# A change to a kernel

A Trainium2 kernel in Tile for eight cores. Each change is traced through the code before it is run; then its result is given, and at the end why.

## The inputs

From the reference program:

~~~python
kernel_name = 'mk_sandwich_d1_jaxref_r8_2d8a92'
~~~

The reference program's inputs, by name, type and shape, before any split over the cores:

~~~text
L0_attn_x: bfloat16 [2, 1024, 128]
L0_attn_w_in: bfloat16 [384, 128]
L0_attn_kernel_offsets: bfloat16 [16, 16]
L0_attn_kernel_amplitudes: bfloat16 [16, 16]
L0_attn_kernel_sharpness: bfloat16 [16, 16]
L0_ffn_ln1_w: bfloat16 [128]
L0_ffn_ln1_b: bfloat16 [128]
L0_ffn_w_qkv: bfloat16 [128, 384]
L0_ffn_w_proj: bfloat16 [128, 128]
L0_ffn_ln2_w: bfloat16 [128]
L0_ffn_ln2_b: bfloat16 [128]
L0_ffn_gate_w: bfloat16 [128, 8]
L0_ffn_gate_b: bfloat16 [8]
L0_ffn_w1: bfloat16 [8, 128, 512]
L0_ffn_w2: bfloat16 [8, 512, 128]
~~~

## The kernel

This version passes the check below.

~~~python
import numpy as np
import ml_dtypes
import concourse.bass as bass
from concourse import mybir
from contextlib import ExitStack
F32 = mybir.dt.float32
BF = mybir.dt.bfloat16
U32 = mybir.dt.uint32
ACT = mybir.ActivationFunctionType
ALU = mybir.AluOpType
H, L, B = 16, 1024, 2
EPS = 1e-5
SC = 1.0 / np.sqrt(8.0)
NE, HID = 8, 512
NREL = 1152
WLEN = 136
THRESH = 2048
GROUPS = [list(range(8))]
def input_shard_spec():
    return {}
def _bf_table():
    t = np.zeros((128, 128 + 128), np.float32)
    t[:, 0:128] = np.eye(128)
    t[:, 128:256] = np.eye(128)[::-1]
    return t.astype(ml_dtypes.bfloat16)
def _f32_table():
    t = np.zeros((128, 128 + 8 + 8 + 2 + 16), np.float32)
    p = np.arange(128)
    t[:, 0:128] = np.eye(128)
    t[p, 128 + p // 16] = 1.0
    t[:, 136:144] = np.arange(8)[None, :]
    t[p, 146 + p // 8] = 1.0
    t[:, 144] = (p // 8) % 2 == 0
    t[:, 145] = (p // 8) % 2 == 1
    return t
def kernel(tc, ins, outs):
    nc = tc.nc
    ins = {k: v[tuple(slice(None) for _ in v.shape)] for k, v in ins.items()}
    x = ins["L0_attn_x"]
    out = outs[0]
    with ExitStack() as es:
        const = es.enter_context(tc.tile_pool(name="const", bufs=1))
        esw = es.enter_context(ExitStack())
        sm = esw.enter_context(tc.tile_pool(name="sm", bufs=3))
        wk = esw.enter_context(tc.tile_pool(name="wk", bufs=2))
        esp = es.enter_context(ExitStack())
        dr = es.enter_context(tc.tile_pool(name="dr", bufs=1, space=bass.MemoryType.DRAM))
        psO = esp.enter_context(tc.tile_pool(name="psO", bufs=2, space=bass.MemoryType.PSUM))
        psM = esp.enter_context(tc.tile_pool(name="psM", bufs=2, space=bass.MemoryType.PSUM))
        ess = es.enter_context(ExitStack())
        pp = ess.enter_context(tc.tile_pool(name="pp", bufs=16))
        psS = ess.enter_context(tc.tile_pool(name="psS", bufs=2, space=bass.MemoryType.PSUM))
        psT = []
        es.enter_context(tc.manual_schedule(engines={mybir.EngineType.PE, mybir.EngineType.Activation, mybir.EngineType.DVE}))
        pid_sp = nc.sync.partition_id()
        pid_act = nc.scalar.partition_id()
        pid_pool = nc.gpsimd.partition_id()
        xa0 = const.tile([128, 8, 128], BF, name="xa0")
        xq = [const.tile([128, 128], BF, name=f"xq{b}") for b in range(B)]
        xk1 = const.tile([128, 128], BF, name="xk1")
        ctab = const.tile([128, 256], BF, name="ctab")
        ftab = const.tile([128, 162], F32, name="ftab")
        win = const.tile([128, 3, 128], BF, name="win")
        kp3 = const.tile([128, 3, 2], BF, name="kp3")
        wqkv = const.tile([128, 384], BF, name="wqkv")
        wproj = const.tile([128, 128], BF, name="wproj")
        gw = const.tile([128, 8], BF, name="gw")
        w1 = const.tile([128, NE, HID], BF, name="w1")
        w2 = const.tile([128, 4, NE, 128], BF, name="w2")
        ln1 = const.tile([128, 2], BF, name="ln1")
        ln2 = const.tile([128, 2], BF, name="ln2")
        ln2w = const.tile([128, 128], BF, name="ln2w")
        ln2b = const.tile([128, 128], BF, name="ln2b")
        gb = const.tile([128, 8], BF, name="gb")
        btab = nc.inline_tensor(_bf_table(), name="btabd")
        ftabd = nc.inline_tensor(_f32_table(), name="ftabd")
        def load_kp(i, n):
            with nc.allow_non_contiguous_dma(reason="tiny"):
                nc.sync.dma_start(out=kp3[:, i, :], in_=ins[f"L0_attn_kernel_{n}"].flatten().rearrange("(g p) -> p g", p=128))
        load_kp(0, "offsets")
        load_kp(1, "sharpness")
        nc.scalar.dma_start(out=xq[0][:], in_=x[0, bass.ds(pid_act * 128, 128), :])
        nc.sync.dma_start(out=xa0[:], in_=x[0].rearrange("(p k) d -> p k d", k=8))
        nc.sync.dma_start(out=ctab[:], in_=btab[:, :])
        nc.sync.dma_start(out=win[:], in_=ins["L0_attn_w_in"].rearrange("(t e) d -> e t d", e=128))
        load_kp(2, "amplitudes")
        nc.sync.dma_start(out=ftab[:], in_=ftabd[:, :])
        nc.sync.dma_start(out=xq[1][:], in_=x[1, bass.ds(pid_sp * 128, 128), :])
        nc.sync.dma_start(out=xk1[:], in_=x[1].rearrange("(p k) d -> p k d", k=8)[:, bass.ds(pid_sp, 1), :].rearrange("p o d -> p (o d)"))
        def load_rest():
            nc.sync.dma_start(out=wqkv[:], in_=ins["L0_ffn_w_qkv"])
            with nc.allow_non_contiguous_dma(reason="tiny"):
                nc.sync.dma_start(out=ln1[:, 0:1], in_=ins["L0_ffn_ln1_w"].unsqueeze(1))
                nc.sync.dma_start(out=ln1[:, 1:2], in_=ins["L0_ffn_ln1_b"].unsqueeze(1))
                nc.sync.dma_start(out=ln2[:, 0:1], in_=ins["L0_ffn_ln2_w"].unsqueeze(1))
                nc.sync.dma_start(out=ln2[:, 1:2], in_=ins["L0_ffn_ln2_b"].unsqueeze(1))
            nc.sync.dma_start(out=wproj[:], in_=ins["L0_ffn_w_proj"])
            nc.sync.dma_start(out=gw[:], in_=ins["L0_ffn_gate_w"])
            nc.sync.dma_start(out=ln2w[:], in_=ins["L0_ffn_ln2_w"].unsqueeze(0).to_broadcast([128, 128]))
            nc.sync.dma_start(out=ln2b[:], in_=ins["L0_ffn_ln2_b"].unsqueeze(0).to_broadcast([128, 128]))
            nc.sync.dma_start(out=gb[:], in_=ins["L0_ffn_gate_b"].unsqueeze(0).to_broadcast([128, 8]))
        def load_moe():
            nc.sync.dma_start(out=w1[:], in_=ins["L0_ffn_w1"].rearrange("e d h -> d e h"))
            for e in range(NE):
                nc.sync.dma_start(out=w2[:, :, e, :], in_=ins["L0_ffn_w2"][e].rearrange("(c p) d -> p c d", p=128))
        ident = ctab[:, 0:128]
        rev = ctab[:, 128:256]
        identf = ftab[:, 0:128]
        m8 = ftab[:, 128:136]
        iota8 = ftab[:, 136:144]
        hmask = ftab[:, 146:162]
        hm = ftab[:, 144:146]
        m16 = ftab[:, 128:136]
        nhalf = const.tile([128, 8], F32, name="nhalf")
        nc.gpsimd.memset(nhalf[:], -0.5)
        base8 = const.tile([128, 8], F32, name="base8")
        nc.gpsimd.iota(base8[:], pattern=[[128, 8]], base=-1023, channel_multiplier=0, allow_small_or_imprecise_dtypes=True)
        mybase = const.tile([128, 1], F32, name="mybase")
        nc.gpsimd.tensor_copy(mybase[:], base8[:, bass.ds(pid_pool, 1)])
        nfi = const.tile([128, NREL], F32, name="nfi")
        nc.gpsimd.iota(nfi[:], pattern=[[1, NREL]], base=0, channel_multiplier=0, allow_small_or_imprecise_dtypes=True)
        warm = const.tile([128, 640], BF, name="warm")
        nc.vector.memset(warm[:], 0.0)
        warm1 = const.tile([128, 128], BF, name="warm1")
        nc.vector.memset(warm1[:], 1.0)
        def warm_pe(ps, n):
            for _ in range(n):
                nc.tensor.matmul(ps[:].rearrange("p a q -> p (a q)")[:, 0:512], warm[:, 0:128], warm[:, 128:640], start=True, stop=True)
        def rsq(out_ap, ve_ap):
            nc.gpsimd.tensor_tensor(out=out_ap, in0=ve_ap, in1=nhalf[:, 0:ve_ap.shape[1]], op=ALU.pow)
        def stats(src, tag, scale=None):
            st = sm.tile([128, 6], F32, name="st" + tag, tag="st" + tag)
            nc.vector.bn_stats(out=st[:], in_=src)
            mv = sm.tile([128, 2], F32, name="mv" + tag, tag="mv" + tag)
            nc.vector.bn_aggr(out=mv[:], in_=st[:])
            return mv
        nb = const.tile([128, 2], F32, name="nb")
        nsh = const.tile([128, 2], F32, name="nsh")
        ampf = const.tile([128, 2], F32, name="ampf")
        A = const.tile([128, 2, 8], BF, name="A")
        G = const.tile([128, 2, NREL], BF, name="G")
        nc.vector.tensor_scalar(out=nb[:], in0=kp3[:, 0, :], scalar1=-1.0, scalar2=mybase[:], op0=ALU.mult, op1=ALU.add)
        nc.vector.scalar_tensor_tensor(out=nsh[:], in0=kp3[:, 1, :], scalar=-1.0, in1=kp3[:, 1, :], op0=ALU.mult, op1=ALU.min)
        for g in range(2):
            sq = wk.tile([128, NREL], F32, name="sq")
            nc.scalar.activation(sq[:], nfi[:], ACT.Square, bias=nb[:, g:g + 1])
            nc.scalar.activation(G[:, g, :], sq[:], ACT.Exp, scale=nsh[:, g:g + 1])
        W = const.tile([128, 8, WLEN, 2], BF, name="W")
        E = const.tile([128, 8, 9, 2], BF, name="E")
        def bias_mm():
            bp = psM.tile([128, 9, 16], F32, name="bp", tag="m")
            Gv = G[:].rearrange("p g (n c) -> p g n c", c=9)
            for g in range(2):
                for c in range(9):
                    nc.tensor.matmul(bp[:, c, 8 * g:8 * g + 8], Gv[:, g, :, c], A[:, g, :], start=True, stop=True)
            return bp
        def bias_tail(bp):
            nc.scalar.activation(E[:].rearrange("p a c b -> p c a b"), bp[:].rearrange("p c (a b) -> p c a b", b=2), ACT.Exp)
            Ed = dr.tile([8, NREL, 2], BF, name="Ed")
            with nc.allow_non_contiguous_dma(reason="36 byte rows"):
                nc.sync.dma_start(out=Ed[:].rearrange("a (p c) b -> p a (c b)", c=9), in_=E[:].rearrange("p a c b -> p a (c b)"))
            src = Ed[:]
            ap = bass.AP(tensor=src.tensor, offset=src.offset, ap=[[16, 128], [2 * NREL, 8], [1, 2 * WLEN]])
            nc.sync.dma_start(out=W[:].rearrange("p a m b -> p a (m b)"), in_=ap)
        def make_qbd(qT_ps, tag):
            q2 = wk.tile([128, 128, 2], BF, name="q2")
            nc.vector.tensor_tensor(out=q2[:], in0=qT_ps.unsqueeze(2).to_broadcast([128, 128, 2]), in1=hm.unsqueeze(1).to_broadcast([128, 128, 2]), op=ALU.mult)
            q = const.tile([128, 8, 256], BF, name="qbd" + tag)
            q2f = q2[:].rearrange("p q b -> p (q b)")
            def part(lo, hi):
                for a in range(lo, hi):
                    nc.vector.tensor_scalar(out=q[:, a, :], in0=q2f, scalar1=m8[:, a:a + 1], scalar2=None, op0=ALU.mult)
            return q, part
        wT = const.tile([128, 3, 128], BF, name="wT")
        def ln_pre(srcs):
            n = len(srcs)
            st = wk.tile([128, 6, 6], F32, name="pst", bufs=4)
            mv = wk.tile([128, 6, 2], F32, name="pmv", bufs=4)
            for k in range(n):
                nc.vector.bn_stats(out=st[:, k, :], in_=srcs[k])
            for k in range(n):
                nc.vector.bn_aggr(out=mv[:, k, :], in_=st[:, k, :])
            rs = wk.tile([128, 6], F32, name="prs", bufs=4)
            ve = wk.tile([128, 6], F32, name="pve", bufs=4)
            nc.vector.tensor_scalar_add(ve[:, 0:n], mv[:, 0:n, 1], EPS)
            rsq(rs[:, 0:n], ve[:, 0:n])
            return mv, rs
        def ln_apply(srcs, mv, rs, engs):
            xn = wk.tile([128, 3, 128], BF, name="xn", bufs=3)
            for k in range(len(srcs)):
                engs[k].tensor_scalar(out=xn[:, k, :], in0=srcs[k], scalar1=mv[:, k, 0:1], scalar2=rs[:, k:k + 1], op0=ALU.subtract, op1=ALU.mult)
            return xn
        def ln_T(xn, mats):
            n = len(mats)
            tpx = psM.tile([128, 3, 128], BF, name="tpx", tag="m")
            xT = wk.tile([128, 3, 128], BF, name="xT", bufs=3)
            for k in range(n):
                nc.tensor.transpose(tpx[:, k, :], xn[:, k, :], mats[k])
            nc.vector.tensor_copy(xT[:, 0:n, :], tpx[:, 0:n, :])
            return xT
        KT0 = const.tile([128, 8, 128], BF, name="KT0")
        Vx0 = const.tile([128, 8, H, 9], BF, name="Vx0")
        nc.gpsimd.memset(Vx0[:, :, :, 8:9], 1.0)
        pay = []
        for i in range(3):
            t = const.tile([128, 272], BF, name=f"pay{i}")
            nc.gpsimd.memset(t[:, 128:272].rearrange("p (h d) -> p h d", d=9)[:, :, 8:9], 1.0)
            pay.append(t)
        ev = [const.tile([128, 8, 272], BF, name=f"ev{i}") for i in range(3)]
        def kv0_mm(xT, i0, n):
            kv = psM.tile([128, 4, 128], F32, name="kv", tag="m")
            nc.tensor.matmul(kv[:, 0:n, :], wT[:, 0, :], xT[:, i0:i0 + n, :], start=True, stop=True)
            for j in range(n):
                nc.tensor.matmul(kv[:, 2 + j, :], xT[:, i0 + j, :], wT[:, 1, :], start=True, stop=True)
            return kv
        def kv0_k(kv, k0, n):
            nc.vector.tensor_copy(KT0[:, k0:k0 + n, :], kv[:, 0:n, :])
        def kv0_v(kv, k0, n):
            nc.vector.tensor_copy(Vx0[:, k0:k0 + n, :, 0:8], kv[:, 2:2 + n, :].rearrange("p k (h d) -> p k h d", d=8))
        def prep_pair(g, mv, rs, engs):
            xn = ln_apply([xa0[:, 2 * g, :], xa0[:, 2 * g + 1, :]], mv, rs, engs)
            yield
            if g > 1:
                yield
            xT = ln_T(xn, [rev, rev])
            yield
            kv = kv0_mm(xT, 0, 2)
            kv0_k(kv, 2 * g, 2)
            kv0_v(kv, 2 * g, 2)
            yield
        def kvq_pay(i, kT_lhs, kT_rhs, v_lhs, v_rhs, q_lhs, q_rhs, tag):
            kv = psM.tile([128, 3, 128], F32, name="kvq", tag="m")
            nc.tensor.matmul(kv[:, 0, :], kT_lhs, kT_rhs, start=True, stop=True)
            nc.tensor.matmul(kv[:, 1, :], v_lhs, v_rhs, start=True, stop=True)
            nc.tensor.matmul(kv[:, 2, :], q_lhs, q_rhs, start=True, stop=True)
            nc.vector.tensor_copy(pay[i][:, 0:128], kv[:, 0, :])
            nc.vector.tensor_copy(pay[i][:, 128:272].rearrange("p (h d) -> p h d", d=9)[:, :, 0:8], kv[:, 1, :].rearrange("p (h d) -> p h d", d=8))
            with tc.collective(replica_groups=GROUPS, shared_outs=[ev[i][:]], sems=1) as cc:
                (recv,) = cc.sems
                inc = cc.remote_dma_broadcast_einops(ev[i][:], pay[i][:], remote_sem=recv, repeat="R p f -> S p R f")
                cc.wait_inc(recv, inc, acquire=[ev[i][:]])
            return make_qbd(kv[:, 2, :], tag)
        qbds = {}
        def prep_b1(mv, rs):
            xn = ln_apply([xq[1][:], xk1[:]], mv, rs, [nc.vector, nc.vector])
            yield
            xT = ln_T(xn, [ident, rev])
            yield
            q, part = kvq_pay(0, wT[:, 0, :], xT[:, 1, :], xT[:, 1, :], wT[:, 1, :], wT[:, 2, :], xT[:, 0, :], "11")
            yield
            part(0, 4)
            yield
            part(4, 8)
            qbds[1] = q
            yield
        o_t, s_t, p_t = {}, {}, {}
        def kt_of(i):
            a, kt = i // 16, (i % 16) // 2
            return KT0[:, kt, :] if a == 0 else ev[a - 1][:, kt, 0:128]
        def v_of(i):
            a, kt = i // 16, (i % 16) // 2
            return Vx0[:, kt, :, :] if a == 0 else ev[a - 1][:, kt, 128:272].rearrange("p (h d) -> p h d", d=9)
        def qk_exp(i):
            half = i % 2
            s = psS.tile([128, 4, 256], F32, name="s", tag="s")
            q = qbds[i // 16]
            for gg in range(2):
                c = 4 * half + 2 * gg
                nc.tensor.matmul(s[:, 2 * gg:2 * gg + 2, :], kt_of(i), q[:, c:c + 2, :], start=True, stop=True)
            p = pp.tile([128, 4, 128, 2], BF, name="p", tag="p")
            nc.scalar.activation(p[:].rearrange("p a q b -> p a (q b)"), s[:], ACT.Exp, scale=float(SC))
            p_t[i] = p
        def mult(i, eng=None):
            half, kt = i % 2, (i % 16) // 2
            sh = 7 - kt
            (eng or nc.vector).tensor_tensor(out=p_t[i][:], in0=p_t[i][:], in1=W[:, 4 * half:4 * half + 4, sh:sh + 128, :], op=ALU.mult)
        def av(i):
            a, half = i // 16, i % 2
            if i % 16 == 0:
                o_t[a] = psO.tile([128, H, 9], F32, name="o", tag="o")
            p = p_t.pop(i)
            for hh in range(8):
                h = 8 * half + hh
                nc.tensor.matmul(
                    o_t[a][:, h, :], p[:, hh // 2, :, hh % 2], v_of(i)[:, h, :],
                    start=(i % 16 == 0 and hh == 0), stop=(i % 16 == 15 and hh == 7), skip_group_check=True,
                )
        flags = const.tile([128, 2, 208], F32, name="flags")
        def in_range(src_ap, c0, lo, hi):
            n = src_ap.shape[1]
            nc.gpsimd.tensor_scalar(out=flags[:, 0, c0:c0 + n], in0=src_ap, scalar1=lo, scalar2=None, op0=ALU.is_ge)
            nc.gpsimd.tensor_scalar(out=flags[:, 1, c0:c0 + n], in0=src_ap, scalar1=hi, scalar2=None, op0=ALU.is_le)
        def normalize(a, dt):
            o = o_t[a]
            li = const.tile([128, H], F32, name=f"li{a}")
            nc.vector.reciprocal(li[:], o[:, :, 8])
            in_range(li[:], 16 * a, 1e-30, 1e10)
            att = wk.tile([128, 128], dt, name=f"att{a}")
            nc.vector.tensor_tensor(
                out=att[:].rearrange("p (h d) -> p h d", d=8), in0=o[:, :, 0:8],
                in1=li[:].unsqueeze(2).to_broadcast([128, H, 8]), op=ALU.mult,
            )
            return att
        x1s, us = [], []
        ln1f = const.tile([128, 2], F32, name="ln1f")
        def post1(b):
            att = normalize(b, F32)
            yield
            mv = stats(att[:], "a")
            ve = sm.tile([128, 1], F32, name="vea")
            nc.vector.tensor_scalar_add(ve[:], mv[:, 1:2], EPS)
            r = sm.tile([128, 1], F32, name="ra")
            rsq(r[:], ve[:])
            yield
            yield
            z = const.tile([128, 128], F32, name=f"z{b}")
            nc.vector.scalar_tensor_tensor(out=z[:], in0=att[:], scalar=r[:], in1=xq[b][:], op0=ALU.mult, op1=ALU.add)
            mz = stats(z[:], "b")
            ve2 = sm.tile([128, 2], F32, name="veb")
            nc.vector.tensor_scalar(out=ve2[:, 0:1], in0=mz[:, 1:2], scalar1=1.0 + EPS, scalar2=EPS * EPS, op0=ALU.mult, op1=ALU.add)
            nc.vector.tensor_scalar_add(ve2[:, 1:2], mz[:, 1:2], EPS)
            r12 = const.tile([128, 2], F32, name=f"rb{b}")
            rsq(r12[:], ve2[:])
            yield
            yield
            xh = wk.tile([128, 128], BF, name="xh")
            nc.vector.tensor_scalar(out=xh[:], in0=z[:], scalar1=mz[:, 0:1], scalar2=r12[:, 0:1], op0=ALU.subtract, op1=ALU.mult)
            mr = sm.tile([128, 1], F32, name="mr")
            nc.gpsimd.tensor_tensor(out=mr[:], in0=mv[:, 0:1], in1=r[:], op=ALU.mult)
            x1 = const.tile([128, 128], F32, name=f"x1_{b}")
            nc.gpsimd.tensor_scalar(out=x1[:], in0=z[:], scalar1=mr[:], scalar2=None, op0=ALU.subtract)
            u = const.tile([128, 128], F32, name=f"u_{b}")
            nc.gpsimd.tensor_scalar(out=u[:], in0=z[:], scalar1=mz[:, 0:1], scalar2=r12[:, 1:2], op0=ALU.subtract, op1=ALU.mult)
            x1s.append(x1)
            us.append(u)
            yield
            tpu = psM.tile([128, 128], BF, name="tpu", tag="m")
            nc.tensor.transpose(tpu[:], xh[:], ident)
            xnT = wk.tile([128, 128], BF, name="xnT")
            nc.vector.tensor_scalar(out=xnT[:], in0=tpu[:], scalar1=ln1f[:, 0:1], scalar2=ln1f[:, 1:2], op0=ALU.mult, op1=ALU.add)
            yield
            q, part = kvq_pay(1 + b, wqkv[:, 128:256], xnT[:], xnT[:], wqkv[:, 256:384], wqkv[:, 0:128], xnT[:], f"2{b}")
            yield
            part(0, 4)
            yield
            part(4, 8)
            qbds[2 + b] = q
            yield
        gwc = const.tile([128, 8], F32, name="gwc")
        gbias = const.tile([128, 8], F32, name="gbias")
        def gate_consts():
            ln2f = const.tile([128, 2], F32, name="ln2f")
            nc.vector.tensor_copy(ln2f[:], ln2[:])
            gws = wk.tile([128, 8], F32, name="gws")
            nc.vector.tensor_scalar(out=gws[:], in0=gw[:], scalar1=ln2f[:, 0:1], scalar2=None, op0=ALU.mult)
            mean1 = const.tile([128, 128], F32, name="mean1")
            nc.vector.memset(mean1[:], 1.0 / 128)
            bcol = wk.tile([128, 128], F32, name="bcol")
            nc.vector.tensor_copy(bcol[:], ln2f[:, 1:2].to_broadcast([128, 128]))
            gwf = wk.tile([128, 8], F32, name="gwf")
            nc.vector.tensor_copy(gwf[:], gw[:])
            yield
            yield
            cp = psM.tile([128, 2, 8], F32, name="cp", tag="m")
            nc.tensor.matmul(cp[:, 0, :], mean1[:], gws[:], start=True, stop=True)
            nc.tensor.matmul(cp[:, 1, :], bcol[:], gwf[:], start=True, stop=True)
            nc.vector.tensor_tensor(out=gwc[:], in0=gws[:], in1=cp[:, 0, :], op=ALU.subtract)
            nc.vector.tensor_tensor(out=gbias[:], in0=gb[:], in1=cp[:, 1, :], op=ALU.add)
            yield
        def gate_part(b, last, T):
            att = normalize(2 + b, BF)
            yield
            tpy = psM.tile([128, 128], BF, name="tpy", tag="m")
            nc.tensor.transpose(tpy[:], att[:], ident)
            yT = wk.tile([128, 128], BF, name="yT")
            nc.vector.tensor_copy(yT[:], tpy[:])
            yield
            pj = psM.tile([128, 128], F32, name="pj", tag="m")
            nc.tensor.matmul(pj[:], yT[:], wproj[:], start=True, stop=True)
            x2 = const.tile([128, 128], F32, name=f"x2_{b}")
            nc.vector.tensor_tensor(out=x2[:], in0=pj[:], in1=us[b][:], op=ALU.add)
            mv = stats(x2[:], "d")
            ve = sm.tile([128, 1], F32, name="ved")
            nc.vector.tensor_scalar_add(ve[:], mv[:, 1:2], EPS)
            r = sm.tile([128, 1], F32, name="rd")
            rsq(r[:], ve[:])
            yield
            tpf = psM.tile([128, 128], F32, name="tpf", tag="m")
            nc.tensor.transpose(tpf[:], x2[:], identf)
            xfT = wk.tile([128, 128], F32, name="xfT")
            if last:
                nc.scalar.copy(xfT[:], tpf[:])
            else:
                nc.vector.tensor_copy(xfT[:], tpf[:])
            yield
            lg = psM.tile([128, 8], F32, name="lg", tag="m")
            nc.tensor.matmul(lg[:], xfT[:], gwc[:], start=True, stop=True)
            xf = wk.tile([128, 128], F32, name="xf")
            lgs = wk.tile([128, 8], F32, name="lgs")
            nc.vector.scalar_tensor_tensor(out=lgs[:], in0=lg[:], scalar=r[:], in1=gbias[:], op0=ALU.mult, op1=ALU.add)
            mx = wk.tile([128, 8], F32, name="mx")
            nc.vector.max(out=mx[:], in_=lgs[:])
            nc.vector.tensor_scalar(out=xf[:], in0=x2[:], scalar1=mv[:, 0:1], scalar2=r[:], op0=ALU.subtract, op1=ALU.mult)
            ix = wk.tile([128, 8], U32, name="ix")
            nc.vector.max_index(out=ix[:], in_max=mx[:], in_values=lgs[:])
            nc.vector.tensor_tensor(out=xf[:], in0=xf[:], in1=ln2w[:], op=ALU.mult)
            oh = const.tile([128, 8], F32, name=f"oh{b}")
            nc.vector.tensor_tensor(out=oh[:], in0=iota8, in1=ix[:, 0:1].to_broadcast([128, 8]), op=ALU.is_equal)
            xfb = wk.tile([128, 128], BF, name="xfb")
            nc.vector.tensor_tensor(out=xfb[:], in0=xf[:], in1=ln2b[:], op=ALU.add)
            yield
            dg = const.tile([128, 8, 128], BF, name=f"dg{b}")
            for e in range(8):
                if last and e % 3 == 2:
                    nc.scalar.activation(dg[:, e, :], ident, ACT.Copy, scale=oh[:, e:e + 1])
                elif last and e == 7:
                    nc.gpsimd.tensor_scalar(out=dg[:, e, :], in0=ident, scalar1=oh[:, e:e + 1], scalar2=None, op0=ALU.mult)
                else:
                    nc.vector.tensor_scalar(out=dg[:, e, :], in0=ident, scalar1=oh[:, e:e + 1], scalar2=None, op0=ALU.mult)
                if e == 3 and not last:
                    yield
            yield
            if last:
                nc.vector.tensor_reduce(out=fmin[:], in_=flags[:], op=ALU.min, axis=mybir.AxisListType.XY)
            xm = [const.tile([128, 4, 128], BF, name=f"xm{b}_{c}") for c in range(2)]
            for c in range(2):
                xmp = (psT[0].tile([128, 4, 128], F32, name="xmp", tag="t") if last else psM.tile([128, 4, 128], F32, name="xmp", tag="m"))
                nc.tensor.matmul(xmp[:], xfb[:], dg[:, 4 * c:4 * c + 4, :], start=True, stop=True)
                if last and c == 1:
                    nc.scalar.copy(xm[c][:], xmp[:])
                else:
                    nc.vector.tensor_copy(xm[c][:], xmp[:])
                if not last:
                    yield
            T.update(x2=x2, xm=xm, dg=dg, oh=oh)
            yield
        def moe_part(b, T):
            x2, xm, dg = T["x2"], T["xm"], T["dg"]
            hT = []
            for g in range(2):
                hp = psT[0].tile([128, 2, 2, 128], F32, name="hp", tag="t")
                for c in range(2):
                    for e in range(8):
                        nc.tensor.matmul(hp[:, 0, c, :], w1[:, e, 128 * (2 * g + c):128 * (2 * g + c) + 128], xm[e // 4][:, e % 4, :], start=(e == 0), stop=(e == 7))
                    if c == 1:
                        h = wk.tile([128, 2, 128], BF, name=f"hT{g}")
                        nc.scalar.activation(h[:], hp[:, 0, :, :], ACT.Gelu_apprx_tanh)
                        hT.append(h)
                    yield
            yp = [psT[0].tile([128, 4, 128], F32, name=f"yp{i}", tag="t") for i in range(2)]
            ym = []
            for g in range(2):
                for half in range(2):
                    for c in range(2):
                        nc.tensor.matmul(yp[half][:], hT[g][:, c, :], w2[:, 2 * g + c, 4 * half:4 * half + 4, :], start=(g == 0 and c == 0), stop=(g == 1 and c == 1))
                    if g == 1:
                        for k in range(2):
                            t = wk.tile([128, 2, 128], BF, name=f"ym{half}{k}")
                            if b == 1 and k == 1:
                                nc.vector.tensor_copy(t[:], yp[half][:, 2 * k:2 * k + 2, :])
                            else:
                                nc.scalar.copy(t[:], yp[half][:, 2 * k:2 * k + 2, :])
                            ym.append(t)
                    yield
            if b == 1:
                fps = psM.tile([128, 16], F32, name="fps", tag="m")
                nc.tensor.matmul(fps[:], warm1[:], good[0][:, :, 128:130], start=True, stop=True)
                nc.vector.tensor_reduce(out=fsum[:], in_=fps[:], op=ALU.add, axis=mybir.AxisListType.X)
                nc.vector.tensor_copy(fint[:], fsum[:])
            ys = psM.tile([128, 128], F32, name="ys", tag="m")
            for e in range(8):
                nc.tensor.matmul(ys[:], dg[:, e, :], ym[e // 2][:, e % 2, :], start=(e == 0), stop=(e == 7))
            x3 = wk.tile([128, 128], F32, name="x3")
            nc.vector.tensor_tensor(out=x3[:], in0=ys[:], in1=x2[:], op=ALU.add)
            mv = stats(x3[:], "e")
            ve = sm.tile([128, 1], F32, name="vee")
            nc.vector.tensor_scalar_add(ve[:], mv[:, 1:2], EPS)
            r = sm.tile([128, 1], F32, name="re")
            rsq(r[:], ve[:])
            yield
            nc.vector.tensor_scalar(out=x3[:], in0=x3[:], scalar1=mv[:, 0:1], scalar2=r[:], op0=ALU.subtract, op1=ALU.mult)
            w = 130 if b == 0 else 128
            ob = const.tile([128, w], BF, name=f"ob{b}")
            nc.vector.tensor_tensor(out=ob[:, 0:128], in0=x3[:], in1=x1s[b][:], op=ALU.add)
            if b == 0:
                nc.vector.tensor_copy(ob[:, 128:130], fmin[:].to_broadcast([128, 2]))
            og = const.tile([128, 8, w], BF, name=f"og{b}")
            with tc.collective(replica_groups=GROUPS, shared_outs=[og[:]], sems=1) as cc:
                (recv,) = cc.sems
                inc = cc.remote_dma_broadcast_einops(og[:], ob[:], remote_sem=recv, repeat="R (a b) f -> S (R a) b f", sizes={"b": 8})
                cc.wait_inc(recv, inc, acquire=[og[:]])
            nc.sync.dma_start(out=out[b].rearrange("(p k) d -> p k d", k=8), in_=og[:, :, 0:128])
            good.append(og)
            yield
        def fallback():
            with ExitStack() as fs:
                fb = fs.enter_context(tc.tile_pool(name="fb", bufs=1))
                fw = fs.enter_context(tc.tile_pool(name="fw", bufs=1))
                fd = fs.enter_context(tc.tile_pool(name="fd", bufs=1, space=bass.MemoryType.DRAM))
                fp = fs.enter_context(tc.tile_pool(name="fp", bufs=2, space=bass.MemoryType.PSUM))
                fl = fs.enter_context(tc.tile_pool(name="fl", bufs=1, space=bass.MemoryType.PSUM))
                xf_ = x.rearrange("b l d -> (b l) d")
                of_ = out[:, :, :].rearrange("b l d -> (b l) d")
                QT = fb.tile([128, 2048], BF, name="fQT")
                KT = fb.tile([128, 2048], BF, name="fKT")
                V = fb.tile([128, 16, 128], BF, name="fV")
                QM = fb.tile([128, 2048], BF, name="fQM")
                AT = fb.tile([128, 16, 128], F32, name="fAT")
                X1 = fb.tile([128, 16, 128], F32, name="fX1")
                U = fb.tile([128, 16, 128], F32, name="fU")
                BW = fb.tile([128, 1920], F32, name="fBW")
                revf = fb.tile([128, 128], F32, name="frev")
                nc.vector.tensor_copy(revf[:], rev)
                par = fb.tile([16, 3, 16], BF, name="fpar")
                for i, n in enumerate(("offsets", "sharpness", "amplitudes")):
                    nc.gpsimd.dma_start(out=par[:, i, :], in_=ins[f"L0_attn_kernel_{n}"])
                pf = fb.tile([16, 3, 16], F32, name="fpf")
                nc.vector.tensor_scalar(out=pf[:, 0, :], in0=par[:, 0, :], scalar1=-1.0, scalar2=None, op0=ALU.mult)
                nc.vector.scalar_tensor_tensor(out=pf[:, 1, :], in0=par[:, 1, :], scalar=-1.0, in1=par[:, 1, :], op0=ALU.mult, op1=ALU.min)
                nc.vector.tensor_copy(pf[:, 2, :], par[:, 2, :])
                rel = fb.tile([16, 1024], F32, name="frel")
                prof = fb.tile([16, 1024], F32, name="fprof")
                ex = fb.tile([16, 1024], F32, name="fex")
                pd = fd.tile([16, 2048], F32, name="fpd")
                for half in range(2):
                    nc.gpsimd.iota(rel[:], pattern=[[-1, 1024]], base=1023 - 1024 * half, channel_multiplier=0, allow_small_or_imprecise_dtypes=True)
                    nc.vector.memset(prof[:], 0.0)
                    with tc.For_i(0, 16, 1) as k:
                        nc.scalar.activation(ex[:], rel[:], ACT.Square, bias=pf[:, 0, bass.ds(k, 1)])
                        nc.scalar.activation(ex[:], ex[:], ACT.Exp, scale=pf[:, 1, bass.ds(k, 1)])
                        nc.vector.scalar_tensor_tensor(out=prof[:], in0=ex[:], scalar=pf[:, 2, bass.ds(k, 1)], in1=prof[:], op0=ALU.mult, op1=ALU.add)
                    nc.gpsimd.dma_start(out=pd[:, 1024 * half:1024 * half + 1024], in_=prof[:])
                wd = fd.tile([16, 128, 1920], F32, name="fwd")
                src = pd[:]
                nc.gpsimd.dma_start(out=wd[:], in_=bass.AP(tensor=src.tensor, offset=src.offset, ap=[[2048, 16], [1, 128], [1, 1920]]))
                def f_ln(src_ap):
                    st = fw.tile([128, 6], F32, name="fst")
                    nc.vector.bn_stats(out=st[:], in_=src_ap)
                    mv = fw.tile([128, 2], F32, name="fmv")
                    nc.vector.bn_aggr(out=mv[:], in_=st[:])
                    ve = fw.tile([128, 1], F32, name="fve")
                    nc.vector.tensor_scalar_add(ve[:], mv[:, 1:2], EPS)
                    r = fw.tile([128, 1], F32, name="fr")
                    nc.gpsimd.tensor_tensor(out=r[:], in0=ve[:], in1=nhalf[:, 0:1], op=ALU.pow)
                    return mv, r
                def f_apply(dst, src_ap, mv, r):
                    nc.vector.tensor_scalar(out=dst, in0=src_ap, scalar1=mv[:, 0:1], scalar2=r[:], op0=ALU.subtract, op1=ALU.mult)
                def f_qkv(t, xT, xTq, wk_, wv_, wq_):
                    kv = fp.tile([128, 3, 128], F32, name="fkv", tag="fa")
                    nc.tensor.matmul(kv[:, 0, :], wk_, xT, start=True, stop=True)
                    nc.tensor.matmul(kv[:, 1, :], xT, wv_, start=True, stop=True)
                    nc.tensor.matmul(kv[:, 2, :], wq_, xTq, start=True, stop=True)
                    nc.vector.tensor_copy(KT[:, bass.ds(t * 128, 128)], kv[:, 0, :])
                    nc.vector.tensor_copy(V[:, bass.ds(t, 1), :], kv[:, 1:2, :])
                    nc.vector.tensor_copy(QT[:, bass.ds(t * 128, 128)], kv[:, 2, :])
                def f_attention(biased):
                    with tc.For_i(0, 16, 1) as h:
                        if biased:
                            nc.gpsimd.dma_start(out=BW[:], in_=wd[bass.ds(h, 1), :, :].rearrange("o c m -> (o c) m"))
                        nc.vector.tensor_scalar(out=QM[:], in0=QT[:], scalar1=hmask[:, bass.ds(h, 1)], scalar2=None, op0=ALU.mult)
                        for b in range(2):
                            with tc.For_i(0, 8, 1) as tq:
                                S = fl.tile([128, 1024], F32, name="fS", tag="fS")
                                for j in range(2):
                                    nc.tensor.matmul(S[:, 512 * j:512 * j + 512], QM[:, bass.ds(tq * 128 + b * 1024, 128)], KT[:, b * 1024 + 512 * j:b * 1024 + 512 * j + 512], start=True, stop=True)
                                lo = fw.tile([128, 1024], F32, name="flo")
                                if biased:
                                    nc.vector.scalar_tensor_tensor(out=lo[:], in0=S[:], scalar=float(SC), in1=BW[:, bass.ds(tq * (-128) + 896, 1024)], op0=ALU.mult, op1=ALU.add)
                                else:
                                    nc.vector.tensor_scalar(out=lo[:], in0=S[:], scalar1=float(SC), scalar2=None, op0=ALU.mult)
                                mx = fw.tile([128, 1], F32, name="fmx")
                                nc.vector.tensor_reduce(out=mx[:], in_=lo[:], op=ALU.max, axis=mybir.AxisListType.X)
                                nmx = fw.tile([128, 1], F32, name="fnmx")
                                nc.vector.tensor_scalar(out=nmx[:], in0=mx[:], scalar1=-1.0, scalar2=None, op0=ALU.mult)
                                P = fw.tile([128, 1024], BF, name="fP")
                                nc.scalar.activation(P[:], lo[:], ACT.Exp, bias=nmx[:])
                                l = fw.tile([128, 1], F32, name="fl_")
                                nc.vector.tensor_reduce(out=l[:], in_=P[:], op=ALU.add, axis=mybir.AxisListType.X)
                                il = fw.tile([128, 1], F32, name="fil")
                                nc.vector.reciprocal(il[:], l[:])
                                pt = fp.tile([128, 8, 128], BF, name="fpt", tag="fb")
                                for kt in range(8):
                                    nc.tensor.transpose(pt[:, kt, :], P[:, 128 * kt:128 * kt + 128], ident)
                                PT = fw.tile([128, 8, 128], BF, name="fPT")
                                nc.vector.tensor_copy(PT[:], pt[:])
                                o = fp.tile([128, 8], F32, name="fo", tag="fa")
                                for kt in range(8):
                                    nc.tensor.matmul(o[:], PT[:, kt, :], V[:, b * 8 + kt, bass.ds(h * 8, 8)], start=(kt == 0), stop=(kt == 7))
                                nc.vector.tensor_scalar(out=AT[:, bass.ds(tq + b * 8, 1), bass.ds(h * 8, 8)], in0=o[:].unsqueeze(1), scalar1=il[:], scalar2=None, op0=ALU.mult)
                with tc.For_i(0, 16, 1) as t:
                    xt = fw.tile([128, 128], BF, name="fxt")
                    nc.gpsimd.dma_start(out=xt[:], in_=xf_[bass.ds(t * 128, 128), :])
                    mv, r = f_ln(xt[:])
                    xn = fw.tile([128, 128], BF, name="fxn")
                    f_apply(xn[:], xt[:], mv, r)
                    tt = fp.tile([128, 2, 128], BF, name="ftt", tag="fb")
                    nc.tensor.transpose(tt[:, 0, :], xn[:], ident)
                    nc.tensor.transpose(tt[:, 1, :], xn[:], rev)
                    xT = fw.tile([128, 2, 128], BF, name="fxT")
                    nc.vector.tensor_copy(xT[:], tt[:])
                    f_qkv(t, xT[:, 0, :], xT[:, 1, :], wT[:, 0, :], wT[:, 1, :], wT[:, 2, :])
                f_attention(True)
                with tc.For_i(0, 16, 1) as t:
                    xt = fw.tile([128, 128], BF, name="fxt")
                    nc.gpsimd.dma_start(out=xt[:], in_=xf_[bass.ds(t * 128, 128), :])
                    ar = fp.tile([128, 128], F32, name="far", tag="fa")
                    nc.tensor.matmul(ar[:], revf[:], AT[:, bass.ds(t, 1), :].rearrange("p o d -> p (o d)"), start=True, stop=True)
                    at = fw.tile([128, 128], F32, name="fat")
                    nc.vector.tensor_copy(at[:], ar[:])
                    mv, r = f_ln(at[:])
                    x1 = fw.tile([128, 128], F32, name="fx1")
                    f_apply(x1[:], at[:], mv, r)
                    nc.vector.tensor_tensor(out=x1[:], in0=x1[:], in1=xt[:], op=ALU.add)
                    nc.vector.tensor_copy(X1[:, bass.ds(t, 1), :], x1[:].unsqueeze(1))
                    mv, r = f_ln(x1[:])
                    u = fw.tile([128, 128], F32, name="fu")
                    f_apply(u[:], x1[:], mv, r)
                    nc.vector.tensor_copy(U[:, bass.ds(t, 1), :], u[:].unsqueeze(1))
                    mv, r = f_ln(u[:])
                    xn = fw.tile([128, 128], BF, name="fxn")
                    f_apply(xn[:], u[:], mv, r)
                    tt = fp.tile([128, 128], BF, name="ftt2", tag="fb")
                    nc.tensor.transpose(tt[:], xn[:], ident)
                    xT = fw.tile([128, 128], BF, name="fxT2")
                    nc.vector.tensor_scalar(out=xT[:], in0=tt[:], scalar1=ln1f[:, 0:1], scalar2=ln1f[:, 1:2], op0=ALU.mult, op1=ALU.add)
                    f_qkv(t, xT[:], xT[:], wqkv[:, 128:256], wqkv[:, 256:384], wqkv[:, 0:128])
                f_attention(False)
                with tc.For_i(0, 16, 1) as t:
                    yb = fw.tile([128, 128], BF, name="fyb")
                    nc.vector.tensor_copy(yb[:], AT[:, bass.ds(t, 1), :].rearrange("p o d -> p (o d)"))
                    tt = fp.tile([128, 128], BF, name="fty", tag="fb")
                    nc.tensor.transpose(tt[:], yb[:], ident)
                    yT = fw.tile([128, 128], BF, name="fyT")
                    nc.vector.tensor_copy(yT[:], tt[:])
                    pj = fp.tile([128, 128], F32, name="fpj", tag="fa")
                    nc.tensor.matmul(pj[:], yT[:], wproj[:], start=True, stop=True)
                    x2 = fw.tile([128, 128], F32, name="fx2")
                    nc.vector.tensor_tensor(out=x2[:], in0=pj[:], in1=U[:, bass.ds(t, 1), :].rearrange("p o d -> p (o d)"), op=ALU.add)
                    mv, r = f_ln(x2[:])
                    tf = fp.tile([128, 128], F32, name="ftf", tag="fa")
                    nc.tensor.transpose(tf[:], x2[:], identf)
                    xfT = fw.tile([128, 128], F32, name="fxfT")
                    nc.vector.tensor_copy(xfT[:], tf[:])
                    lg = fp.tile([128, 8], F32, name="flg", tag="fa")
                    nc.tensor.matmul(lg[:], xfT[:], gwc[:], start=True, stop=True)
                    lgs = fw.tile([128, 8], F32, name="flgs")
                    nc.vector.scalar_tensor_tensor(out=lgs[:], in0=lg[:], scalar=r[:], in1=gbias[:], op0=ALU.mult, op1=ALU.add)
                    m8x = fw.tile([128, 8], F32, name="fm8")
                    nc.vector.max(out=m8x[:], in_=lgs[:])
                    ix = fw.tile([128, 8], U32, name="fix")
                    nc.vector.max_index(out=ix[:], in_max=m8x[:], in_values=lgs[:])
                    oh = fw.tile([128, 8], F32, name="foh")
                    nc.vector.tensor_tensor(out=oh[:], in0=iota8, in1=ix[:, 0:1].to_broadcast([128, 8]), op=ALU.is_equal)
                    xf = fw.tile([128, 128], F32, name="fxf")
                    f_apply(xf[:], x2[:], mv, r)
                    nc.vector.tensor_tensor(out=xf[:], in0=xf[:], in1=ln2w[:], op=ALU.mult)
                    xfb = fw.tile([128, 128], BF, name="fxfb")
                    nc.vector.tensor_tensor(out=xfb[:], in0=xf[:], in1=ln2b[:], op=ALU.add)
                    dg = fw.tile([128, 8, 128], BF, name="fdg")
                    nc.vector.tensor_tensor(out=dg[:], in0=ident.unsqueeze(1).to_broadcast([128, 8, 128]), in1=oh[:].unsqueeze(2).to_broadcast([128, 8, 128]), op=ALU.mult)
                    xm = fw.tile([128, 8, 128], BF, name="fxm")
                    for c in range(2):
                        xp = fp.tile([128, 4, 128], F32, name="fxp", tag="fa")
                        nc.tensor.matmul(xp[:], xfb[:], dg[:, 4 * c:4 * c + 4, :], start=True, stop=True)
                        nc.vector.tensor_copy(xm[:, 4 * c:4 * c + 4, :], xp[:])
                    hT = fw.tile([128, 4, 128], BF, name="fhT")
                    for c in range(4):
                        hp = fp.tile([128, 128], F32, name="fhp", tag="fa")
                        for e in range(8):
                            nc.tensor.matmul(hp[:], w1[:, e, 128 * c:128 * c + 128], xm[:, e, :], start=(e == 0), stop=(e == 7))
                        nc.scalar.activation(hT[:, c, :], hp[:], ACT.Gelu_apprx_tanh)
                    ym = fw.tile([128, 8, 128], BF, name="fym")
                    for half in range(2):
                        yp = fp.tile([128, 4, 128], F32, name="fyp", tag="fa")
                        for c in range(4):
                            nc.tensor.matmul(yp[:], hT[:, c, :], w2[:, c, 4 * half:4 * half + 4, :], start=(c == 0), stop=(c == 3))
                        nc.vector.tensor_copy(ym[:, 4 * half:4 * half + 4, :], yp[:])
                    ys = fp.tile([128, 128], F32, name="fys", tag="fa")
                    for e in range(8):
                        nc.tensor.matmul(ys[:], dg[:, e, :], ym[:, e, :], start=(e == 0), stop=(e == 7))
                    x3 = fw.tile([128, 128], F32, name="fx3")
                    nc.vector.tensor_tensor(out=x3[:], in0=ys[:], in1=x2[:], op=ALU.add)
                    mv, r = f_ln(x3[:])
                    f_apply(x3[:], x3[:], mv, r)
                    ob = fw.tile([128, 128], BF, name="fob")
                    nc.vector.tensor_tensor(out=ob[:], in0=x3[:], in1=X1[:, bass.ds(t, 1), :].rearrange("p o d -> p (o d)"), op=ALU.add)
                    nc.gpsimd.dma_start(out=of_[bass.ds(t * 128, 128), :], in_=ob[:])
        lq = ln_pre([xq[0][:]])
        lk = ln_pre([xa0[:, 0, :], xa0[:, 1, :]])
        l1 = ln_pre([xa0[:, 2, :], xa0[:, 3, :]])
        nc.vector.tensor_copy(ampf[:], kp3[:, 2, :])
        for g in range(2):
            nc.vector.tensor_scalar(out=A[:, g, :], in0=m16, scalar1=ampf[:, g:g + 1], scalar2=None, op0=ALU.mult)
        wps = psS.tile([128, 4, 256], F32, name="wps", tag="s")
        warm_pe(wps, 10)
        tp = psM.tile([128, 3, 128], BF, name="tp", tag="m")
        for i in range(3):
            nc.tensor.transpose(tp[:, i, :], win[:, i, :], ident)
        warm_pe(wps, 3)
        xnq = ln_apply([xq[0][:]], *lq, [nc.vector])
        nc.vector.tensor_copy(wT[:], tp[:])
        xTq = ln_T(xnq, [ident])
        warm_pe(wps, 1)
        xnk = ln_apply([xa0[:, 0, :], xa0[:, 1, :]], *lk, [nc.vector] * 2)
        qp = psM.tile([128, 128], F32, name="qp", tag="m")
        nc.tensor.matmul(qp[:], wT[:, 2, :], xTq[:, 0, :], start=True, stop=True)
        xTk = ln_T(xnk, [rev, rev])
        warm_pe(wps, 2)
        q, part = make_qbd(qp[:], "10")
        kv = kv0_mm(xTk, 0, 2)
        bp = bias_mm()
        warm_pe(wps, 2)
        part(0, 2)
        kv0_k(kv, 0, 2)
        part(2, 4)
        bias_tail(bp)
        load_rest()
        qbds[0] = q
        L23 = [None, None]
        def later(i):
            if i == 0:
                part(4, 8)
                L23[:] = ln_pre([xa0[:, k, :] for k in range(4, 8)] + [xq[1][:], xk1[:]])
            if i == 1:
                kv0_v(kv, 0, 2)
            if i == 4:
                nc.vector.tensor_copy(ln1f[:], ln1[:])
            if i == 10:
                load_moe()
            if i == 40:
                in_range(E[:].rearrange("p a c b -> p (a c b)"), 64, 1e-12, 1e15)
        mults = {8: [0, -1, 2], 9: [3, -4, 5], 10: [6, 8], 11: [-7, 9], 12: [11], 13: [-10, 12], 14: [13], 15: [14], 16: [15]}
        avs = {9: [0], 11: [1, 2], 12: [3], 13: [4, 5], 14: [6], 16: [7, 8], 17: [9], 18: [10, 11], 19: [12, 13], 20: [14, 15], 21: [16, 17], 22: [18], 23: [19]}
        for i in range(18, 34):
            mults[i] = [i - 2]
        mults[17] = []
        mults[18] = [16]
        for i in range(24, 35):
            avs[i] = [i - 4] if i < 34 else [30, 31]
        starts = {2: lambda: prep_pair(2, L23[0][:, 0:2, :], L23[1][:, 0:2], [nc.gpsimd] * 2), 4: lambda: prep_pair(3, L23[0][:, 2:4, :], L23[1][:, 2:4], [nc.gpsimd] * 2), 7: lambda: prep_b1(L23[0][:, 4:6, :], L23[1][:, 4:6]), 38: gate_consts, 21: lambda: post1(0), 35: lambda: post1(1)}
        gens = [prep_pair(1, *l1, [nc.vector] * 2)]
        for i in range(64):
            qk_exp(i)
            later(i)
            for j in mults.get(i, []):
                mult(abs(j), nc.gpsimd if j < 0 else None)
            for j in avs.get(i, []):
                av(j)
            if i >= 34:
                av(i - 2)
            if i in starts:
                gens.append(starts[i]())
            if i == 51:
                T0 = {}
                gens.append(gate_part(0, False, T0))
            for g in list(gens):
                try:
                    next(g)
                except StopIteration:
                    gens.remove(g)
        av(62)
        av(63)
        for g in gens:
            for _ in g:
                pass
        ess.close()
        psT.append(esp.enter_context(tc.tile_pool(name="psT", bufs=4, space=bass.MemoryType.PSUM)))
        T1 = {}
        good = []
        fmin = const.tile([128, 1], F32, name="fmin")
        fsum = const.tile([128, 1], F32, name="fsum")
        fint = const.tile([128, 1], mybir.dt.int32, name="fint")
        ga = gate_part(1, True, T1)
        ma = moe_part(0, T0)
        next(ma)
        for _ in ga:
            next(ma, None)
        mb = moe_part(1, T1)
        for _ in range(4):
            next(mb)
            next(ma, None)
        for _ in ma:
            pass
        for _ in mb:
            pass
        esp.close()
        esw.close()
        val = nc.values_load(fint[0:1, 0:1], min_val=0, max_val=2048)
        with tc.If(val < THRESH, preferred_fallthrough_block=False):
            fallback()
~~~

## The check

Each version is built for the chip and then run in the instruction-level simulator with its race detector on. The run must end, and the outputs must be finite and agree with the reference within bounds. A version can fail by a data race, a semaphore race, a deadlock, NaN or inf, wrong values, a read of memory that it has not written, or a refusal by the build. The simulator fills memory that was never written with NaN and refuses most reads of bytes that still belong to an earlier tile. Tile gives a tile its slot at its first write; tiles of one tag take their slots in the order in which the code first writes them, while other ready work may be reordered; a deadlock over slots is found when the kernel is built. The race detector takes semaphore waits and drains, with what follows from them, as order. Queue order serves between TensorE's matmuls and transposes, except in the row-tile case below; on another engine it does not order a compute instruction's write after an earlier compute instruction's read, whatever the distance. It also counts as data races, when nothing orders them, two engines on one PSUM bank and 32-partition quadrant, reads included; two matmuls from different row tiles of one tiling mode into one bank and quadrant; and two Pool instructions in which different Q7 cores both read or both write the same 16 partitions, the cores being counted from each operand's start partition. A wait on an engine's compute instruction covers its earlier compute instructions. Most reads of SBUF or PSUM bytes last written under another tensor's name are refused, padding included.

## Change 1, to the kernel above

~~~diff
--- before.py
+++ after.py
@@ -148,7 +148,7 @@
         W = const.tile([128, 8, WLEN, 2], BF, name="W")
         E = const.tile([128, 8, 9, 2], BF, name="E")
         def bias_mm():
-            bp = psM.tile([128, 9, 16], F32, name="bp", tag="m")
+            bp = psO.tile([128, 9, 16], F32, name="bp", tag="o")
             Gv = G[:].rearrange("p g (n c) -> p g n c", c=9)
             for g in range(2):
                 for c in range(9):
@@ -687,42 +687,43 @@
                     nc.gpsimd.dma_start(out=of_[bass.ds(t * 128, 128), :], in_=ob[:])
         lq = ln_pre([xq[0][:]])
         lk = ln_pre([xa0[:, 0, :], xa0[:, 1, :]])
-        l1 = ln_pre([xa0[:, 2, :], xa0[:, 3, :]])
-        nc.vector.tensor_copy(ampf[:], kp3[:, 2, :])
-        for g in range(2):
-            nc.vector.tensor_scalar(out=A[:, g, :], in0=m16, scalar1=ampf[:, g:g + 1], scalar2=None, op0=ALU.mult)
         wps = psS.tile([128, 4, 256], F32, name="wps", tag="s")
         warm_pe(wps, 10)
         tp = psM.tile([128, 3, 128], BF, name="tp", tag="m")
         for i in range(3):
             nc.tensor.transpose(tp[:, i, :], win[:, i, :], ident)
-        warm_pe(wps, 3)
         xnq = ln_apply([xq[0][:]], *lq, [nc.vector])
         nc.vector.tensor_copy(wT[:], tp[:])
+        warm_pe(wps, 1)
         xTq = ln_T(xnq, [ident])
         warm_pe(wps, 1)
         xnk = ln_apply([xa0[:, 0, :], xa0[:, 1, :]], *lk, [nc.vector] * 2)
         qp = psM.tile([128, 128], F32, name="qp", tag="m")
         nc.tensor.matmul(qp[:], wT[:, 2, :], xTq[:, 0, :], start=True, stop=True)
+        q, part = make_qbd(qp[:], "10")
+        warm_pe(wps, 1)
         xTk = ln_T(xnk, [rev, rev])
-        warm_pe(wps, 2)
-        q, part = make_qbd(qp[:], "10")
+        warm_pe(wps, 1)
         kv = kv0_mm(xTk, 0, 2)
-        bp = bias_mm()
-        warm_pe(wps, 2)
+        warm_pe(wps, 1)
         part(0, 2)
         kv0_k(kv, 0, 2)
         part(2, 4)
+        qbds[0] = q
+        qk_exp(0)
+        bp = bias_mm()
+        part(4, 8)
+        l1 = ln_pre([xa0[:, 2, :], xa0[:, 3, :]])
+        nc.vector.tensor_copy(ampf[:], kp3[:, 2, :])
+        for g in range(2):
+            nc.vector.tensor_scalar(out=A[:, g, :], in0=m16, scalar1=ampf[:, g:g + 1], scalar2=None, op0=ALU.mult)
+        kv0_v(kv, 0, 2)
         bias_tail(bp)
         load_rest()
-        qbds[0] = q
         L23 = [None, None]
         def later(i):
             if i == 0:
-                part(4, 8)
                 L23[:] = ln_pre([xa0[:, k, :] for k in range(4, 8)] + [xq[1][:], xk1[:]])
-            if i == 1:
-                kv0_v(kv, 0, 2)
             if i == 4:
                 nc.vector.tensor_copy(ln1f[:], ln1[:])
             if i == 10:
@@ -740,7 +741,8 @@
         starts = {2: lambda: prep_pair(2, L23[0][:, 0:2, :], L23[1][:, 0:2], [nc.gpsimd] * 2), 4: lambda: prep_pair(3, L23[0][:, 2:4, :], L23[1][:, 2:4], [nc.gpsimd] * 2), 7: lambda: prep_b1(L23[0][:, 4:6, :], L23[1][:, 4:6]), 38: gate_consts, 21: lambda: post1(0), 35: lambda: post1(1)}
         gens = [prep_pair(1, *l1, [nc.vector] * 2)]
         for i in range(64):
-            qk_exp(i)
+            if i:
+                qk_exp(i)
             later(i)
             for j in mults.get(i, []):
                 mult(abs(j), nc.gpsimd if j < 0 else None)
~~~

### Trace

**Step 1. The diff, hunk by hunk.**
- `bias_mm`: `bp`, [128, 9, 16] F32, moves from `psM` tag "m" to `psO` tag "o".
- Preamble, removals: `l1`, the copy into `ampf` and the two writes of `A` leave their place ahead of `wps`; `warm_pe(wps, 3)` goes, and other warm-up counts change.
- Preamble, moves: `make_qbd` now precedes `xTk`; `qbds[0] = q` and `qk_exp(0)` follow `part(2, 4)`.
- Next comes `bp = bias_mm()`, then `part(4, 8)`, `l1`, `ampf`, the writes of `A`, `kv0_v`, and `bias_tail(bp)`.
- `later`: `part(4, 8)` at 0 and `kv0_v` at 1 are removed.
- Loop: `qk_exp(i)` runs only for i ≥ 1.

**Step 2. `bp` in `psO`.** `bp` needs 9·16·4 = 576 bytes per partition, and `o` is [128, 16, 9] F32, also 576 bytes. Either fits one 2 KiB bank, so tag "o" keeps two banks. The first writes under "o" are `bp`, then `o_t[0]` (i = 9), `o_t[1]` (i = 21), and later `o_t[2]` and `o_t[3]`. `o_t[1]` takes the slot that `bp` left, after the reader of `bp`, the `Exp` in `bias_tail`. That reader is traced before the loop, so no cycle of slots arises here. Neither the bank count nor the tile size grows.

**Step 3. Tag "m" order.** First writes are now `tp`, `tpx` (q), `qp`, `tpx` (k), `kv`, and then the loop's tiles. With two slots, `qp` waits for the read of `tp` by `tensor_copy(wT[:], tp[:])`, which is earlier on the vector queue. `tpx` (k) waits for the first `xT` copy, also earlier. `kv` waits for the last read of `qp`, which is the `q2` multiply in `make_qbd`, now issued before `ln_T(xnk, ...)`. The next "m" tile is `tpx` of `prep_pair(1)`, needing the slot of `tpx` (k), long read. The `kv` tile after it needs the slot of the first `kv`, whose last reader `kv0_v(kv, 0, 2)` now comes before the loop. Every release precedes its need in program order.

**Step 4. Tag "s" and `qk_exp(0)`.** `wps` has one slot and `s` for i = 0 the other; i = 1 takes the slot of `wps`, whose last use is the final `warm_pe(wps, 1)`. `qk_exp(0)` reads `kt_of(0) = KT0[:, 0, :]`, written by `kv0_k(kv, 0, 2)`, and `q[:, 0:2, :]` and `q[:, 2:4, :]`, written by `part(0, 2)` and `part(2, 4)`. `qbds[0] = q` is set one line before. For i = 1, half = 1 reads `q[:, 4:8, :]`, written by `part(4, 8)` ahead of the loop. Each operand has a writer first.

**Step 5. Operands of `bias_mm` at its new place.** It runs
`nc.tensor.matmul(bp[:, c, 8 * g:8 * g + 8], Gv[:, g, :, c], A[:, g, :], start=True, stop=True)`
18 times. First trip g = 0, c = 0: the stationary operand is `G`, written much earlier by `nc.scalar.activation(G[:, g, :], sq[:], ACT.Exp, ...)`. The moving operand is `A[:, 0, :]`, [128, 8] BF. Who writes `A` before this?

The only writers in the kernel are
`nc.vector.tensor_scalar(out=A[:, g, :], in0=m16, scalar1=ampf[:, g:g + 1], ...)`
for g = 0 and 1. Before the change they stood ahead of `wps`, so the matmuls read after them. Now the sequence is `qk_exp(0)`, `bp = bias_mm()`, `part(4, 8)`, `l1 = ...`, `ampf`, and only then `A`. The function is called, not deferred: `bias_mm` is no generator, and its matmuls are traced at the call.

**Step 6. Could the later write still come first on the machine?** Dependencies are recorded from the order in which instructions are traced. With the read traced first, the pair is a write after a read: the vector write of `A` is made to wait for the matmuls, not the reverse. `manual_schedule` covers PE and DVE, so neither queue is rearranged in the useful direction. Trip g = 0, c = 0, a middle trip g = 0, c = 8, and the last trip g = 1, c = 8 all read `A` with no earlier write. `A` is a `const` tile with bufs=1; it has neither a memset nor a DMA, and it takes its slot only at its first write, which lies later. So the 16 values per partition come from bytes never written under this name, on every schedule.

**Step 7. What would follow if the read were let through.** The bytes hold the simulator's NaN fill; every `bp` column would be NaN, then `E`, `Ed` and `W` through `bias_tail`, and the probabilities through `mult`. The unwritten read is met before any of that. The order is not racy: the dependency orders the write after the read, so there is no unordered pair on `A`.

**Step 8. Remaining places.** `bias_tail(bp)` still follows `bp`, and `W` is first read at i = 8. `ln_pre` draws `pst` four times (`lq`, `lk`, `l1`, `L23`) for bufs=4, as before. `l1` exists before `gens` uses it. `kv0_v` writes `Vx0[:, 0:2]` before `av(0)` at i = 9. `ampf` is written before `A` reads it. None of these adds a fault.

**Step 9. Weighing.** One fault stands: `bias_mm` reads `A` ahead of its only writers, with certainty. The forecast is a failure on a read of never-written memory. A build refusal for a tile without a slot is a smaller possibility, and NaN downstream comes later than the read itself.

Verdict before the run: it reads memory that it has not written, or goes out of bounds (chance of passing: 2 in 100).

### Result

The version read memory that it had not written, or went out of bounds.

~~~text
concourse.bass_interp.WorkerFailure: Worker process crashed during simulation: 1 (exit code 1), 2 (exit code 1), 3 (exit code 1), 4 (exit code 1), 5 (exit code 1), 6 (exit code 1), 7 (exit code 1), 8 (exit code 1)
Worker 1 raised RuntimeError: Attempt to read data for sbuf tensor A_168 (id: 33) accessed memory that's uninitialized
(The other workers' errors are in this exception's `raised`, and on stderr.)
~~~

## Trying a fix

Step 5 found this. `A_168` (id: 33) in the message is the tile `A`, the moving operand of the matmuls in `bias_mm`, whose only writers stand below the call. The copy into `ampf` and both writes of `A` have to precede it.

~~~diff
--- before.py
+++ after.py
@@ -712,10 +712,10 @@
         qbds[0] = q
         qk_exp(0)
+        nc.vector.tensor_copy(ampf[:], kp3[:, 2, :])
+        for g in range(2):
+            nc.vector.tensor_scalar(out=A[:, g, :], in0=m16, scalar1=ampf[:, g:g + 1], scalar2=None, op0=ALU.mult)
         bp = bias_mm()
         part(4, 8)
         l1 = ln_pre([xa0[:, 2, :], xa0[:, 3, :]])
-        nc.vector.tensor_copy(ampf[:], kp3[:, 2, :])
-        for g in range(2):
-            nc.vector.tensor_scalar(out=A[:, g, :], in0=m16, scalar1=ampf[:, g:g + 1], scalar2=None, op0=ALU.mult)
         kv0_v(kv, 0, 2)
         bias_tail(bp)
~~~

Both slices of `A` now have a writer before the 18 matmuls, and those writers need only `kp3` and `ftab`, whose loads come earlier. No tile or bank is added: 2 banks for `psO`, 2 for `psM` and 4 for `psS` make 8. The moved `bp`, the first tile of tag "o", is released by the `Exp` in `bias_tail` before `o_t[1]` needs its slot. A second fault hidden by the first read is possible but unlikely. Chance of passing: 93 in 100.

The patched version passed the check.

The pass confirms that both slices of `A` are written before `bias_mm` reads them, and that tag "o" carries `bp` without a fault; the patched version was not run on a chip. The patch cures the fault. It puts three small vector instructions ahead of `part(4, 8)`, which the change had first. Moving the call `bp = bias_mm()` below the writes of `A` would spare that.

## Why change 1 failed

Dependencies follow traced order, so a write traced after a read can only wait for it. Before the change, the writes of `A` ahead of `wps` protected `bias_mm`. A chip would be harmed: leftover SBUF bytes would reach the probabilities through `E` and `W`. Only an `E`, or a reciprocal sum `li` of the attention, outside its bounds in `in_range` would lead to `fallback()`, which reads neither `A` nor `W`. No chip run shows this.

The trace in hindsight. Steps 5 and 6 decided it, and they hold. The result settles the doubt in step 9: the build accepted the tile, and the simulator stopped at the read itself, before any NaN reached `bp`. The pass of the patched version, which keeps `bp` in `psO` and the early `qk_exp(0)`, agrees with the slot orders of steps 2 to 4.

To carry over. When a preamble is reordered so that a call which emits instructions moves, list each operand that the helper reads from the enclosing scope and check that its writer is still traced before the call.
